# A change to a kernel

A Trainium2 kernel in raw Bass. Each change is traced through the code before it is run; then its result is given, and at the end why.

## The inputs

The reference program's inputs, by name, type and shape:

~~~text
x: float32 [64, 128, 256]
adj: int32 [64, 128, 128]
L0_gnn_ln1_g: float32 [256]
L0_gnn_ln1_b: float32 [256]
L0_gnn_ln2_g: float32 [256]
L0_gnn_ln2_b: float32 [256]
L0_gnn_wq: float32 [256, 256]
L0_gnn_bq: float32 [256]
L0_gnn_wk: float32 [256, 256]
L0_gnn_bk: float32 [256]
L0_gnn_wv: float32 [256, 256]
L0_gnn_bv: float32 [256]
L0_gnn_wo: float32 [256, 256]
L0_gnn_bo: float32 [256]
L0_gnn_w1: float32 [256, 1024]
L0_gnn_b1: float32 [1024]
L0_gnn_w2: float32 [1024, 256]
L0_gnn_b2: float32 [256]
L1_gnn_Wq: float32 [256, 256]
L1_gnn_Wk: float32 [256, 256]
L1_gnn_Wv: float32 [256, 256]
L1_gnn_Wo: float32 [256, 256]
L1_gnn_bo: float32 [256]
L1_gnn_gamma: float32 [256]
L1_gnn_beta: float32 [256]
~~~

## The kernel

This version passes the check below. Parts that the changes do not touch are left out, as marked.

~~~python
import concourse.bass as bass
from concourse import mybir
from contextlib import ExitStack
GRAPHS, NODES, D = 64, 128, 256
HEADS = 8
HD = D // HEADS
HIDDEN = 4 * D
PER = 4
GROUPS = GRAPHS // PER + 1
TOK = PER * NODES
KT = D // 128
HT = HIDDEN // 128
HPT = 128 // HD
WARM = 10
EPS = 1e-5
# ... lines 16 to 22 stand in the diff
def pairs(g):
    return range(size(g) // 2)
# ... lines 25 to 34 left out
def toks(g):
    return slice(0, NODES * size(g))
def of_pair(q):
    return slice(2 * q, 2 * q + 2)
def build(nc, x, adj, ln1_g, ln1_b, ln2_g, ln2_b, wq, bq, wk, bk, wv, bv, wo, bo, w1, b1, w2, b2,
# ... lines 40 to 48 left out
    with ExitStack() as ctx:
# ... lines 50 to 55 left out
        wq_p, wk_p, wv_p = (parts(n, [128, KT, D]) for n in ("wq", "wk", "wv"))
        wo_p = parts("wo", [128, KT, D])
        w1_p = parts("w1", [128, KT, HIDDEN])
        w2_p = parts("w2", [128, HT, D])
        qk1_p = parts("qk1", [128, KT, D])
        vo1_p = parts("vo1", [128, KT, D])
# ... lines 62 to 67 left out
        cols = {n: vec_cols[:, first_col[n]:first_col[n] + k] for n, _, k in vectors}
        ln1_gs = sb("ln1_gs", [128, KT])
        rows = {n: sb(n + "_r", [128, D]) for n in ("bo", "b2", "bo1", "gamma", "beta")}
        ident = sb("ident", [128, 128])
        minus_half = sb("minus_half", [128, PER])
        probe = sb("probe", [128, 1])
# ... lines 74 to 82 left out
        nx = sb("nx", [128, PER, D])
        nxT = parts("nxT", [128, KT, TOK])
# ... lines 85 to 94 left out
        x1_b2 = sb("x1_b2", [128, PER, D])
        n2T = parts("n2T", [128, KT, TOK])
        hT = parts("hT", [128, HT, TOK])
        x2 = sb("x2", [128, PER, D])
# ... lines 99 to 117 left out
        raw = {"wk": x1[:, 0:KT, :], "wq": x1[:, KT:2 * KT, :], "wv": square(pen1[:, :, :]),
               "wq1": x2[:, 0:KT, :], "wk1": x2[:, KT:2 * KT, :],
               "wv1": square(p1[:, :, :]), "wo1": square(p1T[:, :, :])}
# ... lines 121 to 127 stand in the diff
        def ln_of(n, g):
            return lns[4 if n == 3 and is_last(g) else n]
        bank = [ctx.enter_context(nc.psum_tensor(f"bank{i}", [128, 512], f32)) for i in range(8)]
        av_bank, wo_bank = 0, 1
        up_bank = (4, 5, 6, 7)
        down_bank = (4, 5)
        nx_bank, k_bank, q_bank, v_bank = (6, 7), (5, 6), (5, 4), (6, 5)
        x2_bank, t_bank, s1_bank, vo_bank = (7, 4), (7, 4), 5, (6, 7)
        p1_bank, av1_bank, n2_bank = 4, (6, 7), (6, 7)
# ... lines 137 to 147 stand in the diff
        adj_load = sem("adj_load")
        out_store = sem("out_store")
        dve_half, pool_ident = sem("dve_half"), sem("pool_ident")
        pe_cols, dve_cols = sem("pe_cols"), sem("dve_cols")
        act_hi, dve_lo = sem("act_hi"), sem("dve_lo")
        pe_shift, dve_shift = sem("pe_shift"), sem("dve_shift")
        pe_l1, pe_l1_mm = sem("pe_l1"), sem("pe_l1_mm")
        dve_l1, act_l1 = sem("dve_l1"), sem("act_l1")
# ... lines 156 to 160 left out
        pe_up, pe_down = sem("pe_up"), sem("pe_down")
# ... lines 162 to 164 left out
        act_nxT = sem("act_nxT")
        act_k, act_q, act_v = sem("act_k"), sem("act_q"), sem("act_v")
        act_p, act_pT = sem("act_p"), sem("act_pT")
        act_attn, act_wo, dve_wo = sem("act_attn"), sem("act_wo"), sem("dve_wo")
        act_n2T = sem("act_n2T")
        act_h, act_h_hi = sem("act_h"), sem("act_h_hi")
# ... lines 171 to 174 left out
        dve_nxT = sem("dve_nxT")
        dve_s, dve_r, dve_p = sem("dve_s"), sem("dve_r"), sem("dve_p")
        dve_pT, dve_attn, dve_x1 = sem("dve_pT"), sem("dve_attn"), sem("dve_x1")
        dve_n2T = sem("dve_n2T")
        dve_h = sem("dve_h")
# ... lines 180 to 182 left out
        dve_s1, dve_r1 = sem("dve_s1"), sem("dve_r1")
# ... lines 184 to 250 left out
        def _(pe):
            mm, tr = nc.tensor.matmul, nc.tensor.transpose
            def mm3(out, a, b, first=True, last=True):
                (a_hi, a_lo), (b_hi, b_lo) = a, b
                mm(out, a_hi, b_hi, start=first, stop=False)
                mm(out, a_hi, b_lo, start=False, stop=False)
                return mm(out, a_lo, b_hi, start=False, stop=last)
            def both(p, *index):
                return [part[index] for part in p]
            def nodes(b):
                return slice(128 * b, 128 * b + 128)
            def row(b):
                return slice(D * (b % 2), D * (b % 2) + D)
# ... lines 264 to 267 left out
            def shift_columns(dst, w, b, cols_out):
                for m in range(cols_out):
                    for t in range(KT):
                        last = mm(dst[:, m:m + 1], w(t, m), b[:, t:t + 1], start=(t == 0), stop=(t == KT - 1))
                return last
            def shifts_kq():
# ... lines 274 to 278 left out
                last.then_inc(pe_shift, 1)
            def shift_v():
                pe.wait_ge(w_load["wv"], 16)
                shift_columns(bank[5][:, 0:KT], lambda t, m: raw["wv"][:, t, nodes(m)],
                              cols["ln1_b"], KT).then_inc(pe_shift, 1)
            def shift_bo():
# ... lines 285 to 333 stand in the diff
                    pe.wait_ge(act_v, pair0(g) + 1)
                for t in range(KT):
                    last = mm3(bank[k_bank[m]][:, toks(g)], both(wk_p, ALL, t, nodes(m)), both(nxT, ALL, t, toks(g)),
                               t == 0, t == KT - 1)
                last.then_inc(pe_k, 1)
            def project_q(g, m, B=False):
                if m == 0:
# ... lines 341 to 346 stand in the diff
                last.then_inc(pe_q, 1)
# ... lines 348 to 356 stand in the diff
                if q == 0:
# ... lines 358 to 365 stand in the diff
                        part = slice(HD * r, HD * r + HD)
                        last = mm(bank[r][:, nodes(place)], qT[part, t, nodes(b)], kT[part, t, nodes(b)],
                                  start=True, stop=True, tile_position=(HD * r, 0))
                last.then_inc(pe_s, 1)
            def p_transpose(g, q):
                for r in range(HPT):
                    pe.wait_ge(dve_p, 4 * (pair0(g) + q) + r + 1)
                    for place in range(4):
                        last = tr(bank[r][:, nodes(place)], p_s[:, r, place, :], ident[:, :])
                    last.then_inc(pe_pT, 1)
            def attend(g, q):
# ... lines 377 to 385 left out
            def out_project(g, q):
# ... lines 387 to 394 left out
            def n2_transpose(g, P, B):
# ... lines 396 to 404 left out
            def mlp_up(g, j, A):
                if j == 0:
                    pe.wait_ge(dve_n2T, 2 * g + 2)
# ... lines 408 to 413 stand in the diff
                    pe.wait_ge(act_v, pair0(g + 1) + size(g + 1) // 2)
                elif j == 2:
                    pe.wait_ge(dve_y, graph0(g) - 2 if not isinstance(g, int) or g > 1 else graph0(g))
                elif j == 3:
                    pe.wait_ge(dve_y, graph0(g))
# ... lines 419 to 425 stand in the diff
                if q == 0:
                    pe.wait_ge(dve_h, HT * g + 5)
                for b in (2 * q, 2 * q + 1):
                    for j in range(HT):
                        if b == 0:
                            pe.wait_ge(dve_h, HT * g + j + 1)
                        last = mm3(bank[at("down", g)[q]][:, row(b)], both(hT, ALL, j, nodes(b)), both(w2_p, ALL, j),
                                   j == 0, j == HT - 1)
                last.then_inc(pe_down, 1)
            def x2_transpose(g):
                pe.wait_ge(dve_x2, pair0(g) + size(g) // 2)
                for t in range(KT):
                    for b in range(size(g)):
                        last = tr(bank[at("x2", g)[t]][:, nodes(b)], home("x2", g)[:, b, 128 * t:128 * t + 128], ident[:, :])
                    last.then_inc(pe_x2T, 1)
            def t_project(g):
# ... lines 442 to 448 left out
            def scores1(g, P):
# ... lines 450 to 453 left out
                for b in range(size(g)):
                    for t in range(KT):
                        last = mm(bank[at("s1", g)][:, nodes(b)], home("tT", g)[:, t, nodes(b)], home("x2T_f", g)[:, t, nodes(b)],
                                  start=(t == 0), stop=(t == KT - 1))
                last.then_inc(pe_s1, 1)
            def vo_project(g, q, A):
                if isinstance(g, int) and g == 0:
                    pe.wait_ge(dve_lo, SPLIT["vo1"])
                if A:
                    pe.wait_ge(dve_n2T, 2 * g + 3 + q)
                for b in (2 * q, 2 * q + 1):
                    for t in range(KT):
                        last = mm3(bank[at("vo", g)[q]][:, row(b)], both(home("x2T", g), ALL, t, nodes(b)), both(vo1_p, ALL, t),
                                   t == 0, t == KT - 1)
                last.then_inc(pe_vo, 1)
            def p1_transpose(g):
                pe.wait_ge(act_p1, graph0(g) + size(g))
                for b in range(size(g)):
                    last = tr(bank[at("p1", g)][:, nodes(b)], home("p1", g)[:, b, :], ident[:, :])
                last.then_inc(pe_p1T, 1)
            def attend1(g):
# ... lines 475 to 478 left out
                for q in pairs(g):
                    for b in (2 * q, 2 * q + 1):
                        last = mm(bank[at("av1", g)[q]][:, row(b)], home("p1T", g)[:, b, :], home("vo", g)[:, b, :], start=True, stop=True)
                    last.then_inc(pe_av1, 1)
# ... lines 483 to 494 stand in the diff
                if B:
                    mlp_up(gb, 4, A)
# ... lines 497 to 502 left out
                if A:
                    out_project(ga, 0)
                if B:
# ... lines 506 to 514 stand in the diff
                if B and size(gb) > 2:
                    mlp_down(gb, 1)
# ... lines 517 to 545 left out
                if P and size(gp) > 2:
                    if B:
                        pe.wait_ge(dve_s1, gb + 1)
# ... lines 549 to 554 stand in the diff
                p_transpose(ga, 0)
                mlp_up(gb, 4, True)
# ... lines 557 to 584 left out
            vector_columns()
            warm(3)
            norm_transpose(0)
            shifts_kq()
            pe.wait_ge(dve_nxT, 2)
            pe.wait_ge(dve_lo, SPLIT["wk"])
            project_k(0, 0)
            project_k(0, 1)
            pe.wait_ge(dve_lo, SPLIT["wq"])
            project_q(0, 0)
            project_q(0, 1)
            scores(0, 0)
            shift_v()
# ... lines 598 to 621 stand in the diff
            turn(GROUPS - 1, GROUPS - 2, GROUPS - 3)
            last_turn(GROUPS - 1, GROUPS - 2)
        @block.scalar
        def _(act):
            run = nc.scalar.activation
            for n, src, k in vectors[:4]:
                act.dma_start(vec_rows[first_col[n]:first_col[n] + k, :], src.rearrange("(t p) -> t p", p=128)).then_inc(vec_load, 16)
            def identity(dst, src, **kw):
                return run(dst, src, ACT.Identity, **kw)
# ... lines 631 to 640 left out
            def high_w2():
                act.wait_ge(w_load["w2"], 32)
                for i in range(2):
                    last = run(w2_p[0][:, 4 * i:4 * i + 4, :], w2_raw[i], ACT.Copy)
                last.then_inc(act_hi, 1)
            def layer1_high(k):
                w, scale = ((qk1_p, SCALE1), (vo1_p, 1.0))[k]
                act.wait_ge(pe_l1_mm, 1 + k)
                run(w[0][:, :, :], bank[l1_mm_bank[k]][:, :].rearrange("p (m d) -> p m d", m=KT), ACT.Copy,
                    scale=scale).then_inc(act_hi, 1)
            def l1_copy(i, n):
                act.wait_ge(pe_l1, 1 + i)
                run(l1_T[n], bank[l1_bank[i]][:, :].rearrange("p (c d) -> p c d", c=KT), ACT.Identity).then_inc(act_l1, 1)
# ... lines 654 to 664 stand in the diff
                run(qT[:, t, toks(g)], bank[q_bank[t]][:, toks(g)], ACT.Identity, bias=cols["bq"][:, t:t + 1]).then_inc(act_q, 1)
            def v_copy(g, q):
# ... lines 667 to 673 stand in the diff
                    last = run(bank[r][:, NODES * place:NODES * place + NODES], p_s[:, r, place, :], ACT.Exp, scale=-1.0,
                               bias=neg_max[:, r, place:place + 1], accum_out=psum[:, r, place:place + 1])
                last.then_inc(act_p, 1)
            def pT_copy(g, q, r):
                act.wait_ge(pe_pT, 4 * (pair0(g) + q) + r + 1)
                run(pT[:, r, :, :], bank[r][:, :].rearrange("p (h n) -> p h n", h=4), ACT.Identity).then_inc(act_pT, 1)
            def high_wo():
                act.wait_ge(w_load["wo"], 16)
                run(wo_p[0][:, :, :], raw["wo"], ACT.Copy).then_inc(act_wo, 1)
            def attn_high(g, q):
                act.wait_ge(pe_av, pair0(g) + q + 1)
                act.wait_ge(pe_wo, pair0(g) + q)
                identity(avT[0][:, :, :], bank[av_bank][:, :].rearrange("p (h n) -> p h n", h=4)).then_inc(act_attn, 1)
            def n2T_copy(g):
                for t in range(KT):
                    act.wait_ge(pe_n2T, 2 * g + t + 1)
# ... lines 690 to 696 stand in the diff
                identity(hT[0][:, j, toks(g)], h).then_inc(act_h_hi, 1)
            def x2T_copy(g):
                for t in range(KT):
                    act.wait_ge(pe_x2T, 2 * g + t + 1)
                    identity(home("x2T_f", g)[:, t, toks(g)], bank[at("x2", g)[t]][:, toks(g)]).then_inc(act_x2T, 1)
            def x2T_high(g):
                for t in range(KT):
                    act.wait_ge(act_x2T, 2 * g + t + 1)
                    identity(home("x2T", g)[0][:, t, toks(g)], home("x2T_f", g)[:, t, toks(g)]).then_inc(act_x2T_hi, 1)
            def t_copy(g):
                act.wait_ge(pe_t, 2 * g + 1)
                run(home("tT", g)[:, 0, toks(g)], bank[at("t", g)[0]][:, toks(g)], ACT.Identity).then_inc(act_t, 1)
            def exps1(g):
# ... lines 710 to 715 left out
            def vo_copy(g, q=0):
                act.wait_ge(pe_vo, pair0(g) + q + 1)
                run(home("vo", g)[:, of_pair(q), :], bank[at("vo", g)[q]][:, :].rearrange("p (b d) -> p b d", b=2), ACT.Identity).then_inc(act_vo, 1)
            def p1T_copy(g):
                act.wait_ge(pe_p1T, g + 1)
                run(home("p1T", g)[:, 0:size(g), :], bank[at("p1", g)][:, toks(g)].rearrange("p (b n) -> p b n", b=size(g)),
                    ACT.Identity).then_inc(act_p1T, 1)
            def turn(gp, ga, gb):
                P, A, B = gp is not None, ga is not None, gb is not None
# ... lines 725 to 735 left out
                if A:
                    attn_high(ga, 0)
                if B:
# ... lines 739 to 746 stand in the diff
                if P:
                    nxT_copy(gp)
# ... lines 749 to 775 left out
                if P:
                    exps(gp, 0, 1)
                    if size(gp) > 2:
# ... lines 779 to 784 stand in the diff
                gelu(gb, 1)
                pT_copy(ga, 0, 0)
# ... lines 787 to 815 left out
            act.wait_ge(dve_shift, 1)
            high("wq", wq_p, ln1_gs)
            high("wv", wv_p, cols["ln1_g"])
            act.wait_ge(dve_shift, 4)
            k_copy(0, 0)
            k_copy(0, 1)
            q_copy(0, 0)
            q_copy(0, 1)
# ... lines 824 to 852 stand in the diff
            turn(GROUPS - 1, GROUPS - 2, GROUPS - 3)
            last_turn(GROUPS - 1, GROUPS - 2)
        @block.vector
        def _(dve):
            V = nc.vector
            V.memset(minus_half[:, :], -0.5).then_inc(dve_half, 1)
            def low(dst, src, hi, gain=None):
                if gain is None:
                    return V.tensor_tensor(dst, src, hi.bitcast(f32), ALU.subtract)
                return V.scalar_tensor_tensor(out=dst, in0=src, scalar=gain, in1=hi.bitcast(f32),
                                              op0=ALU.mult, op1=ALU.subtract)
            def shifts_kq():
                dve.wait_ge(pe_shift, 1)
                V.tensor_tensor(cols["bk"], bank[2][:, 0:KT], cols["bk"], ALU.add).then_inc(dve_shift, 1)
                V.tensor_tensor(cols["bq"], bank[2][:, KT:2 * KT], cols["bq"], ALU.add).then_inc(dve_shift, 1)
                dve.wait_ge(dve_shift, 3)
                V.tensor_scalar(cols["bq"], cols["bq"], SCALE0, None, ALU.mult).then_inc(dve_shift, 1)
            def shift_v():
                dve.wait_ge(pe_shift, 2)
                V.tensor_tensor(cols["bv"], bank[5][:, 0:KT], cols["bv"], ALU.add).then_inc(dve_shift, 1)
                dve.wait_ge(dve_shift, 5)
                dve.wait_ge(dve_lo, SPLIT["wq"])
                V.tensor_copy(bv_cols, cols["bv"][:, :, None].to_broadcast([128, KT, 128])).then_inc(dve_shift, 1)
# ... lines 876 to 885 stand in the diff
                    last = low(w[1][:, t, :], raw[n][:, t, :], w[0][:, t, :], gain[:, t:t + 1])
                last.then_inc(dve_lo, 1)
            def low_w1(t):
                dve.wait_ge(act_hi, SPLIT["w1"])
                last = low(w1_p[1][:, t, :], w1_raw[t], w1_p[0][:, t, :], cols["ln2_g"][:, t:t + 1])
                if t == KT - 1:
                    last.then_inc(dve_lo, 1)
            def low_w2(i):
                dve.wait_ge(act_hi, SPLIT["w2"])
                last = low(w2_p[1][:, 4 * i:4 * i + 4, :], w2_raw[i], w2_p[0][:, 4 * i:4 * i + 4, :])
                if i == 1:
                    last.then_inc(dve_lo, 1)
            def l1_copy(i, n):
                dve.wait_ge(pe_l1, 1 + i)
                V.tensor_copy(l1_T[n], bank[l1_bank[i]][:, :].rearrange("p (c d) -> p c d", c=KT)).then_inc(dve_l1, 1)
            def l1_low(k, n, w, scale):
                dve.wait_ge(act_hi, SPLIT[n])
                low(w[1][:, :, :], bank[l1_mm_bank[k]][:, :].rearrange("p (m d) -> p m d", m=KT), w[0][:, :, :],
                    scale).then_inc(dve_lo, 1)
            def sums(n, g, src, graphs):
                for b in graphs:
                    V.bn_stats(ln_of(n, g)["stats"][:, b, :], src[:, b, :]).then_inc(ln_dve[n], 1)
            def moments(n, g):
# ... lines 909 to 911 left out
                for b in range(k):
                    V.bn_aggr(t["mv"][:, b, :], t["stats"][:, b, :]).then_inc(s, 1)
# ... lines 914 to 925 left out
            def sums1(g):
# ... lines 927 to 931 left out
            def norm1(g):
                if not (isinstance(g, int) and g < 2):
                    dve.wait_ge(pe_n2T, 2 * g - 2)
                normed(1, g, x_of(g), nx)
# ... lines 936 to 942 stand in the diff
                    dve.wait_ge(pool_bias, g + 1)
# ... lines 944 to 949 left out
            def divided(g, q, r):
# ... lines 951 to 956 left out
            def pT_copy(g, q, r):
                dve.wait_ge(pe_pT, 4 * (pair0(g) + q) + r + 1)
                V.tensor_copy(pT[:, r, :, :], bank[r][:, :].rearrange("p (h n) -> p h n", h=4)).then_inc(dve_pT, 1)
            def low_wo():
                dve.wait_ge(act_wo, 1)
                low(wo_p[1][:, :, :], raw["wo"], wo_p[0][:, :, :]).then_inc(dve_wo, 1)
            def attn_low(g, q):
                dve.wait_ge(act_attn, pair0(g) + q + 1)
                low(avT[1][:, :, :], bank[av_bank][:, :].rearrange("p (h n) -> p h n", h=4),
                    avT[0][:, :, :]).then_inc(dve_attn, 1)
            def residual1(g, q, B):
# ... lines 968 to 972 left out
                V.tensor_tensor(x1[:, of_pair(q), :], bank[wo_bank][:, :].rearrange("p (b d) -> p b d", b=2),
                                x_bo[:, of_pair(q), :], ALU.add).then_inc(dve_x1, 1)
            def sums2(g, q):
                dve.wait_ge(dve_x1, pair0(g) + q + 1)
                dve.sem_inc(stand_dve, 1)
                sums(2, g, x1, (2 * q, 2 * q + 1))
            def norm2(g):
                normed(2, g, x1, nx)
            def n2T_low(g):
                for t in range(KT):
                    dve.wait_ge(act_n2T, 2 * g + t + 1)
# ... lines 984 to 990 stand in the diff
                    dve.wait_ge(pool_x1b, g + 1)
                    if not is_last(g):
                        dve.wait_ge(dve_y, graph0(g))
                V.tensor_tensor(home("x2", g)[:, of_pair(q), :], bank[at("down", g)[q]][:, :].rearrange("p (b d) -> p b d", b=2),
                                x1_b2[:, of_pair(q), :], ALU.add).then_inc(dve_x2, 1)
            def x2T_low(g):
                for t in range(KT):
                    dve.wait_ge(act_x2T_hi, 2 * g + t + 1)
                    x_p = home("x2T", g)
                    low(x_p[1][:, t, toks(g)], bank[at("x2", g)[t]][:, toks(g)], x_p[0][:, t, toks(g)]).then_inc(dve_x2T, 1)
            def t_copy(g):
                dve.wait_ge(pe_t, 2 * g + 2)
                V.tensor_copy(home("tT", g)[:, 1, toks(g)], bank[at("t", g)[1]][:, toks(g)]).then_inc(dve_t, 1)
            def biased1(g):
# ... lines 1005 to 1011 left out
            def vo_copy(g, q=1):
                dve.wait_ge(pe_vo, pair0(g) + q + 1)
                V.tensor_copy(vo[:, of_pair(q), :], bank[at("vo", g)[q]][:, :].rearrange("p (b d) -> p b d", b=2)).then_inc(dve_vo, 1)
            def inverse_sums1(g):
                dve.wait_ge(act_p1, graph0(g) + size(g))
                V.reciprocal(rsum1[:, 0:size(g)], sum1[:, 0:size(g)]).then_inc(dve_r1, 1)
            def residual3(g, q):
# ... lines 1019 to 1048 left out
            def turn(gp, ga, gb, gc):
                P, A, B, C = gp is not None, ga is not None, gb is not None, gc is not None
# ... lines 1051 to 1086 left out
                        moments(2, ga)
                if A2:
# ... lines 1089 to 1096 stand in the diff
                if A2:
                    divided(ga, 1, 1)
# ... lines 1099 to 1137 left out
                        residual3(gb, q)
                if P:
# ... lines 1140 to 1145 stand in the diff
                pT_copy(ga, 0, 1)
                pT_copy(ga, 0, 3)
# ... lines 1148 to 1192 left out
            V.tensor_copy(vec_cols[:, :], bank[4][:, 0:COLS]).then_inc(dve_cols, 1)
            dve.wait_ge(dve_cols, 1)
            V.tensor_scalar(ln1_gs[:, :], cols["ln1_g"], SCALE0, None, ALU.mult).then_inc(dve_shift, 1)
# ... lines 1196 to 1198 left out
            low_weight("wq", wq_p, ln1_gs)
            shifts_kq()
# ... lines 1201 to 1240 stand in the diff
            turn(GROUPS - 1, GROUPS - 2, GROUPS - 3, GROUPS - 4)
            last_turn(GROUPS - 1, GROUPS - 2, GROUPS - 3)
        @block.gpsimd
        def _(pool):
            P = nc.gpsimd
            P.memset(ident[:, :], 0.0).then_inc(pool_ident, 1)
# ... lines 1247 to 1294 left out
                P.tensor_tensor(x_bo[:, 0:2, :], x_bo[:, 0:2, :], row_of("bo", 2), ALU.add).then_inc(pool_xbo, 1)
# ... lines 1296 to 1299 left out
                P.tensor_tensor(x_bo[:, 0:k, :], xs[:, 0:k, :], row_of("bo", k), ALU.add).then_inc(pool_xbo, 1)
# ... lines 1301 to 1322 left out
            def turn(gp, ga, gb, gc):
                P, A, B, C = gp is not None, ga is not None, gb is not None, gc is not None
# ... lines 1325 to 1403 left out
~~~

## The check

Each version is built for the chip and then run in the instruction-level simulator with its race detector on. The run must end, and the outputs must be finite and agree with the reference within bounds. A version can fail by a data race, a semaphore race, a deadlock, NaN or inf, wrong values, a read of memory that it has not written, or a refusal by the build. The simulator fills memory that was never written with NaN and refuses most reads of bytes that still belong to an earlier tile. The race detector takes semaphore waits and drains, with what follows from them, as order. Queue order serves between TensorE's matmuls and transposes, except in the row-tile case below; on another engine it does not order a compute instruction's write after an earlier compute instruction's read, whatever the distance. It also counts as data races, when nothing orders them, two engines on one PSUM bank and 32-partition quadrant, reads included; two matmuls from different row tiles of one tiling mode into one bank and quadrant; and two Pool instructions in which different Q7 cores both read or both write the same 16 partitions, the cores being counted from each operand's start partition. A wait on an engine's compute instruction covers its earlier compute instructions. Most reads of SBUF or PSUM bytes last written under another tensor's name are refused, padding included.

## Change 1, to the kernel above

~~~diff
--- before.py
+++ after.py
@@ -16,7 +16,7 @@
 SCALE0 = 1.0 / float(HD) ** 0.5
 SCALE1 = 1.0 / float(D) ** 0.5
 MASKED = -1.0e30
-SPLIT = {n: i + 1 for i, n in enumerate(("wk", "wq", "wv", "w1", "w2", "qk1", "vo1"))}
+SPLIT = {n: i + 1 for i, n in enumerate(("wk", "wq", "wv", "w1", "qk1", "w2", "vo1"))}
 ALL = slice(None)
 def size(g):
     return 2 if isinstance(g, int) and g in (0, GROUPS - 1) else PER
@@ -121,7 +121,7 @@
         raw["wo"] = kT[:, :, 2 * NODES:]
         w1_raw = (flat(x2T_f[:, :, :]), flat(tT[:, :, :]))
         w2_raw = (y[:, :, :], vo[:, :, :])
-        l1_T = {"wq1": x1_b2[:, 0:KT, :], "wk1": x1_b2[:, KT:2 * KT, :], "wv1": x2[:, 0:KT, :]}
+        l1_T = {"wq1": x1_b2[:, 0:KT, :], "wk1": x1_b2[:, KT:2 * KT, :], "wv1": x2[:, KT:2 * KT, :]}
         bv_cols = x1[:, KT, :].rearrange("p (t n) -> p t n", t=KT)
         lns = {n: dict(stats=sb(f"stats{n}", [128, PER, 6]), mv=sb(f"mv{n}", [128, PER, 2]),
                        ve=sb(f"ve{n}", [128, PER]), rstd=sb(f"rstd{n}", [128, PER])) for n in (1, 2, 3, 4)}
@@ -137,11 +137,20 @@
         usual_banks = dict(up=up_bank, down=down_bank, n2=n2_bank, x2=x2_bank, t=t_bank, s1=s1_bank, vo=vo_bank,
                            p1=p1_bank, av1=av1_bank)
         own_banks = dict(up=(0, 1, 2, 3), down=(0,), n2=(2, 3), x2=(2, 3), t=(2, 3), s1=1, vo=(0,), p1=3, av1=(2,))
-        l1_bank, l1_mm_bank = (5, 4, 5), (7, 5)
+        l1_bank, l1_mm_bank = (4, 7, 5), (7, 5)
+        first_banks = dict(nx=((6, 7), (4, 7)), n2=(4, 5))
         def at(n, g):
             if n == "n2" and isinstance(g, int) and g == 0:
-                return own_banks["n2"]
+                return first_banks["n2"]
+            if n == "nx":
+                return first_banks["nx"][g] if isinstance(g, int) and g < 2 else nx_bank
             return (own_banks if is_last(g) else usual_banks)[n]
+        def v_at(g, q):
+            return v_bank[0] if isinstance(g, int) and g == 1 else v_bank[q]
+        def up_place(g, j):
+            if isinstance(g, int) and g == 0:
+                return bank[up_bank[j // 2]][:, D * (j % 2):D * (j % 2) + D]
+            return bank[at("up", g)[j % 4]][:, toks(g)]
         w_load = {n: sem(f"{n}_load") for n in ("wk", "wq", "wv", "wo", "w1", "w2", "l1")}
         vec_load, row_load, bo_load = sem("vec_load"), sem("row_load"), sem("bo_load")
         x0_load, x_load = sem("x0_load"), sem("x_load")
@@ -285,49 +294,50 @@
                 pe.wait_ge(dve_shift, 6)
                 pe.wait_ge(w_load["wo"], 16)
                 for t in range(KT):
-                    last = mm(bank[4][:, 0:D], bv_cols[:, t, :], raw["wo"][:, t, :], start=(t == 0), stop=(t == KT - 1))
+                    last = mm(bank[5][:, 0:D], bv_cols[:, t, :], raw["wo"][:, t, :], start=(t == 0), stop=(t == KT - 1))
                 last.then_inc(pe_shift, 1)
             def shifts_up():
                 pe.wait_ge(w_load["w1"], 32)
-                shift_columns(bank[7], lambda t, m: w1_raw[t][:, nodes(m)], cols["ln2_b"], HT).then_inc(pe_shift, 1)
+                pe.wait_ge(act_v, 1)
+                shift_columns(bank[6], lambda t, m: w1_raw[t][:, nodes(m)], cols["ln2_b"], HT).then_inc(pe_shift, 1)
             def warm(k):
                 for _ in range(k):
                     mm(bank[0][:, 0:128], ident[:, :], ident[:, :], start=True, stop=True)
             def l1_transpose(i):
                 pe.wait_ge(w_load["l1"], L1_ALL)
-                pe.wait_ge(*((dve_shift, 6), (dve_shift, 7), (dve_l1, 1))[i])
+                if i < 2:
+                    pe.wait_ge(dve_nxT, 4)
+                else:
+                    pe.wait_ge(dve_h, 4)
                 for c in range(KT):
                     for r in range(KT):
                         last = tr(bank[l1_bank[i]][:, D * c + 128 * r:D * c + 128 * r + 128],
                                   raw[("wq1", "wk1", "wv1")[i]][:, r, 128 * c:128 * c + 128], ident[:, :])
                 last.then_inc(pe_l1, 1)
-            def l1_product(k):
+            def l1_product(k, m):
                 if k == 0:
+                    pe.wait_ge(act_l1, 2)
+                else:
                     pe.wait_ge(dve_l1, 1)
-                    pe.wait_ge(act_l1, 1)
-                else:
-                    pe.wait_ge(act_l1, 2)
-                    pe.wait_ge(dve_h, 6)
                 n, rhs = (("wq1", l1_T["wk1"]), ("wv1", raw["wo1"]))[k]
-                for m in range(KT):
-                    for c in range(KT):
-                        last = mm(bank[l1_mm_bank[k]][:, D * m:D * m + D], l1_T[n][:, c, 128 * m:128 * m + 128],
-                                  rhs[:, c, :], start=(c == 0), stop=(c == KT - 1))
-                last.then_inc(pe_l1_mm, 1)
+                for c in range(KT):
+                    last = mm(bank[l1_mm_bank[k]][:, D * m:D * m + D], l1_T[n][:, c, 128 * m:128 * m + 128],
+                              rhs[:, c, :], start=(c == 0), stop=(c == KT - 1))
+                if m == KT - 1:
+                    last.then_inc(pe_l1_mm, 1)
             def norm_transpose(g):
-                if isinstance(g, int) and g == 1:
-                    pe.wait_ge(act_v, 1)
-                    pe.wait_ge(dve_shift, 8)
+                if isinstance(g, int) and g == 2:
+                    pe.wait_ge(act_v, 3)
                 pe.wait_ge(ln_dve[1], ln_end(g))
                 for t in range(KT):
                     for b in range(size(g)):
-                        last = tr(bank[nx_bank[t]][:, nodes(b)], nx[:, b, 128 * t:128 * t + 128], ident[:, :])
+                        last = tr(bank[at("nx", g)[t]][:, nodes(b)], nx[:, b, 128 * t:128 * t + 128], ident[:, :])
                     last.then_inc(pe_nxT, 1)
             def project_k(g, m):
                 if isinstance(g, int) and g <= 2:
                     if g == 1:
                         pe.wait_ge(dve_nxT, 4)
-                        pe.wait_ge(act_l1, 2)
+                        pe.wait_ge(dve_shift, 7 + m)
                     elif g == 2:
                         pe.wait_ge(dve_lo, SPLIT["vo1"])
                 if m == 1 and not (isinstance(g, int) and g <= 1):
@@ -341,6 +351,8 @@
                     pe.wait_ge(act_k, 2 * g + 1)
                 elif B:
                     pe.wait_ge(dve_t, g - 1)
+                elif isinstance(g, int) and g == 1:
+                    pe.wait_ge(act_l1, 1)
                 for t in range(KT):
                     last = mm3(bank[q_bank[m]][:, toks(g)], both(wq_p, ALL, t, nodes(m)), both(nxT, ALL, t, toks(g)),
                                t == 0, t == KT - 1)
@@ -348,9 +360,11 @@
             def project_v(g, q):
                 if q == 0:
                     pe.wait_ge(dve_nxT, 2 * g + 2)
+                if isinstance(g, int) and g == 1:
+                    pe.wait_ge(*((act_k, 4), (dve_h, 6))[q])
                 for b in (2 * q, 2 * q + 1):
                     for t in range(KT):
-                        last = mm3(bank[v_bank[q]][:, row(b)], both(nxT, ALL, t, nodes(b)), both(wv_p, ALL, t),
+                        last = mm3(bank[v_at(g, q)][:, row(b)], both(nxT, ALL, t, nodes(b)), both(wv_p, ALL, t),
                                    t == 0, t == KT - 1)
                 last.then_inc(pe_v, 1)
             def scores(g, q):
@@ -358,8 +372,6 @@
                     pe.wait_ge(act_k, 2 * g + 2)
                     pe.wait_ge(act_q, 2 * g + 2)
                 pe.wait_ge(dve_x1, pair0(g) + q)
-                if isinstance(g, int) and g == 1:
-                    pe.wait_ge(dve_n2T, 2)
                 for place in range(4):
                     b, t = 2 * q + place // 2, place % 2
                     for r in range(HPT):
@@ -408,6 +420,11 @@
                 if is_last(g):
                     if j >= 4:
                         pe.wait_ge(dve_h, HT * g + j - 3)
+                elif isinstance(g, int) and g == 0:
+                    if j == 4:
+                        pe.wait_ge(act_v, 2)
+                    elif j == 6:
+                        pe.wait_ge(dve_lo, SPLIT["qk1"])
                 elif j == 0:
                     pe.wait_ge(act_p1T, g)
                 elif j == 1 and A:
@@ -419,7 +436,7 @@
                 elif j >= 4:
                     pe.wait_ge(dve_h, HT * g + j - 3)
                 for t in range(KT):
-                    last = mm3(bank[at("up", g)[j % 4]][:, toks(g)], both(w1_p, ALL, t, nodes(j)), both(n2T, ALL, t, toks(g)),
+                    last = mm3(up_place(g, j), both(w1_p, ALL, t, nodes(j)), both(n2T, ALL, t, toks(g)),
                                t == 0, t == KT - 1)
                 last.then_inc(pe_up, 1)
             def mlp_down(g, q):
@@ -483,12 +500,7 @@
             def turn(gp, ga, gb):
                 P, A, B = gp is not None, ga is not None, gb is not None
                 A2 = A and size(ga) > 2
-                first = isinstance(gb, int) and gb == 0
-                if first:
-                    pe.wait_ge(dve_lo, SPLIT["w1"])
                 for j in range(4):
-                    if first and j == 3:
-                        pe.wait_ge(dve_lo, SPLIT["qk1"])
                     mlp_up(gb, j, A)
                 if A:
                     p_transpose(ga, 0)
@@ -506,9 +518,6 @@
                     mlp_up(gb, 7, A)
                 if A2:
                     scores(ga, 1)
-                if first:
-                    l1_product(1)
-                    pe.wait_ge(dve_lo, SPLIT["w2"])
                 mlp_down(gb, 0)
                 if P:
                     norm_transpose(gp)
@@ -549,6 +558,39 @@
                     project_v(gp, 1)
                 if B:
                     attend1(gb)
+            def first_turn():
+                pe.wait_ge(dve_lo, SPLIT["w1"])
+                for j in range(HT):
+                    mlp_up(0, j, True)
+                p_transpose(1, 0)
+                attend(1, 0)
+                out_project(1, 0)
+                l1_transpose(2)
+                scores(1, 1)
+                project_v(1, 1)
+                pe.wait_ge(dve_lo, SPLIT["w2"])
+                mlp_down(0, 0)
+                norm_transpose(2)
+                l1_product(1, 0)
+                l1_product(1, 1)
+                project_v(2, 0)
+                x2_transpose(0)
+                project_k(2, 0)
+                p_transpose(1, 1)
+                project_k(2, 1)
+                attend(1, 1)
+                t_project(0)
+                out_project(1, 1)
+                project_q(2, 0)
+                project_q(2, 1, True)
+                scores1(0, True)
+                scores(2, 0)
+                n2_transpose(1, True, True)
+                pe.wait_ge(dve_s1, 1)
+                project_v(2, 1)
+                vo_project(0, 0, True)
+                p1_transpose(0)
+                attend1(0)
             def last_turn(ga, gb):
                 for j in range(4):
                     mlp_up(gb, j, True)
@@ -598,24 +640,23 @@
             pe.wait_ge(dve_lo, SPLIT["wv"])
             project_v(0, 0)
             shift_bo()
+            norm_transpose(1)
             shifts_up()
-            l1_transpose(0)
-            norm_transpose(1)
-            l1_transpose(1)
-            p_transpose(0, 0)
-            attend(0, 0)
-            l1_transpose(2)
-            out_project(0, 0)
             project_k(1, 0)
             project_k(1, 1)
-            n2_transpose(0, False, False)
+            l1_transpose(0)
+            p_transpose(0, 0)
+            l1_transpose(1)
+            attend(0, 0)
             project_q(1, 0)
+            out_project(0, 0)
             project_q(1, 1)
+            l1_product(0, 0)
             scores(1, 0)
             project_v(1, 0)
-            project_v(1, 1)
-            l1_product(0)
-            turn(2, 1, 0)
+            n2_transpose(0, False, False)
+            l1_product(0, 1)
+            first_turn()
             turn(3, 2, 1)
             with pe.Fori(3, GROUPS - 2) as g:
                 turn(g + 1, g, g - 1)
@@ -654,11 +695,13 @@
             def nxT_copy(g):
                 for t in range(KT):
                     act.wait_ge(pe_nxT, 2 * g + t + 1)
-                    identity(nxT[0][:, t, toks(g)], bank[nx_bank[t]][:, toks(g)]).then_inc(act_nxT, 1)
+                    identity(nxT[0][:, t, toks(g)], bank[at("nx", g)[t]][:, toks(g)]).then_inc(act_nxT, 1)
             def k_copy(g, t):
                 act.wait_ge(pe_k, 2 * g + t + 1)
                 if t == 0:
                     act.wait_ge(pe_s, pair0(g))
+                    if isinstance(g, int) and g == 1:
+                        act.wait_ge(dve_wo, 1)
                 run(kT[:, t, toks(g)], bank[k_bank[t]][:, toks(g)], ACT.Identity, bias=cols["bk"][:, t:t + 1]).then_inc(act_k, 1)
             def q_copy(g, t):
                 act.wait_ge(pe_q, 2 * g + t + 1)
@@ -667,7 +710,7 @@
                 act.wait_ge(pe_v, pair0(g) + q + 1)
                 act.wait_ge(pe_av, pair0(g) - 1 if q == 0 and not (isinstance(g, int) and g < 2) else pair0(g))
                 identity(v[:, of_pair(q), :, :],
-                         bank[v_bank[q]][:, :].rearrange("p (b h d) -> p b h d", b=2, h=HEADS)).then_inc(act_v, 1)
+                         bank[v_at(g, q)][:, :].rearrange("p (b h d) -> p b h d", b=2, h=HEADS)).then_inc(act_v, 1)
             def exps(g, q, r):
                 act.wait_ge(dve_s, 4 * (pair0(g) + q) + r + 1)
                 for place in range(4):
@@ -690,7 +733,7 @@
                     identity(n2T[0][:, t, toks(g)], bank[at("n2", g)[t]][:, toks(g)]).then_inc(act_n2T, 1)
             def gelu(g, j):
                 act.wait_ge(pe_up, HT * g + j + 1)
-                h = bank[at("up", g)[j % 4]][:, toks(g)]
+                h = up_place(g, j)
                 run(h, h, ACT.Gelu, bias=cols["b1"][:, j:j + 1]).then_inc(act_h, 1)
                 act.wait_ge(act_h, HT * g + j + 1)
                 act.wait_ge(pe_down, pair0(g))
@@ -739,8 +782,6 @@
                     for j in range(5, HT):
                         gelu(gb, j)
                     run(probe[:, :], minus_half[:, 0:1], ACT.Exp)
-                if isinstance(gb, int) and gb == 0:
-                    layer1_high(1)
                 if A2:
                     for r in range(HPT):
                         exps(ga, 1, r)
@@ -779,6 +820,44 @@
                         v_copy(gp, 1)
                     exps(gp, 0, 2)
                     exps(gp, 0, 3)
+            def first_turn():
+                run(probe[:, :], minus_half[:, 0:1], ACT.Gelu)
+                gelu(0, 0)
+                pT_copy(1, 0, 0)
+                pT_copy(1, 0, 2)
+                gelu(0, 1)
+                gelu(0, 2)
+                attn_high(1, 0)
+                for j in range(3, HT):
+                    gelu(0, j)
+                run(probe[:, :], minus_half[:, 0:1], ACT.Exp)
+                v_copy(1, 1)
+                exps(1, 1, 0)
+                exps(1, 1, 1)
+                nxT_copy(2)
+                exps(1, 1, 2)
+                layer1_high(1)
+                exps(1, 1, 3)
+                x2T_copy(0)
+                x2T_high(0)
+                pT_copy(1, 1, 0)
+                pT_copy(1, 1, 2)
+                v_copy(2, 0)
+                k_copy(2, 0)
+                attn_high(1, 1)
+                k_copy(2, 1)
+                t_copy(0)
+                q_copy(2, 0)
+                q_copy(2, 1)
+                exps1(0)
+                n2T_copy(1)
+                exps(2, 0, 0)
+                v_copy(2, 1)
+                exps(2, 0, 1)
+                vo_copy(0)
+                p1T_copy(0)
+                exps(2, 0, 2)
+                exps(2, 0, 3)
             def last_turn(ga, gb):
                 run(probe[:, :], minus_half[:, 0:1], ACT.Gelu)
                 gelu(gb, 0)
@@ -824,29 +903,29 @@
             high_wo()
             exps(0, 0, 0)
             v_copy(0, 0)
-            for r in range(1, HPT):
-                exps(0, 0, r)
+            exps(0, 0, 1)
+            nxT_copy(1)
+            exps(0, 0, 2)
+            exps(0, 0, 3)
+            k_copy(1, 0)
+            k_copy(1, 1)
             pT_copy(0, 0, 0)
-            nxT_copy(1)
             pT_copy(0, 0, 2)
+            l1_copy(0, "wq1")
             l1_copy(1, "wk1")
             attn_high(0, 0)
             high_w1()
-            l1_copy(2, "wv1")
-            high_w2()
-            k_copy(1, 0)
-            k_copy(1, 1)
-            n2T_copy(0)
             q_copy(1, 0)
             q_copy(1, 1)
+            high_w2()
             exps(1, 0, 0)
+            n2T_copy(0)
+            layer1_high(0)
             exps(1, 0, 1)
             v_copy(1, 0)
-            v_copy(1, 1)
             exps(1, 0, 2)
             exps(1, 0, 3)
-            layer1_high(0)
-            turn(2, 1, 0)
+            first_turn()
             turn(3, 2, 1)
             with act.Fori(3, GROUPS - 2) as g:
                 turn(g + 1, g, g - 1)
@@ -876,10 +955,10 @@
             def shift_bo():
                 dve.wait_ge(pe_shift, 3)
                 dve.wait_ge(bo_load, 16)
-                V.tensor_tensor(rows["bo"][:, :], bank[4][:, 0:D], rows["bo"][:, :], ALU.add).then_inc(dve_shift, 1)
+                V.tensor_tensor(rows["bo"][:, :], bank[5][:, 0:D], rows["bo"][:, :], ALU.add).then_inc(dve_shift, 1)
             def shifts_up():
                 dve.wait_ge(pe_shift, 4)
-                V.tensor_tensor(cols["b1"], bank[7][:, 0:HT], cols["b1"], ALU.add).then_inc(dve_shift, 1)
+                V.tensor_tensor(cols["b1"], bank[6][:, 0:HT], cols["b1"], ALU.add).then_inc(dve_shift, 1)
             def low_weight(n, w, gain):
                 dve.wait_ge(act_hi, SPLIT[n])
                 for t in range(KT):
@@ -936,7 +1015,7 @@
             def nxT_low(g):
                 for t in range(KT):
                     dve.wait_ge(act_nxT, 2 * g + t + 1)
-                    low(nxT[1][:, t, toks(g)], bank[nx_bank[t]][:, toks(g)], nxT[0][:, t, toks(g)]).then_inc(dve_nxT, 1)
+                    low(nxT[1][:, t, toks(g)], bank[at("nx", g)[t]][:, toks(g)], nxT[0][:, t, toks(g)]).then_inc(dve_nxT, 1)
             def biased(g, q, r):
                 dve.wait_ge(pe_s, pair0(g) + q + 1)
                 if q == 0 and r == 0:
@@ -984,7 +1063,7 @@
                     low(n2T[1][:, t, toks(g)], bank[at("n2", g)[t]][:, toks(g)], n2T[0][:, t, toks(g)]).then_inc(dve_n2T, 1)
             def h_low(g, j):
                 dve.wait_ge(act_h_hi, HT * g + j + 1)
-                low(hT[1][:, j, toks(g)], bank[at("up", g)[j % 4]][:, toks(g)], hT[0][:, j, toks(g)]).then_inc(dve_h, 1)
+                low(hT[1][:, j, toks(g)], up_place(g, j), hT[0][:, j, toks(g)]).then_inc(dve_h, 1)
             def residual2(g, q):
                 dve.wait_ge(pe_down, pair0(g) + q + 1)
                 if q == 0:
@@ -1089,8 +1168,6 @@
                     biased(ga, 1, 1)
                     biased(ga, 1, 2)
                     biased(ga, 1, 3)
-                    if isinstance(gb, int) and gb == 0:
-                        l1_low(1, "vo1", vo1_p, 1.0)
                     divided(ga, 1, 0)
                 if B:
                     residual2(gb, 0)
@@ -1140,6 +1217,56 @@
                     divided(gp, 0, 1)
                     divided(gp, 0, 2)
                     divided(gp, 0, 3)
+            def first_turn():
+                divided(1, 0, 0)
+                divided(1, 0, 1)
+                sums1(2)
+                divided(1, 0, 2)
+                divided(1, 0, 3)
+                moments(1, 2)
+                h_low(0, 0)
+                pT_copy(1, 0, 1)
+                pT_copy(1, 0, 3)
+                h_low(0, 1)
+                h_low(0, 2)
+                attn_low(1, 0)
+                h_low(0, 3)
+                h_low(0, 4)
+                residual1(1, 0, True)
+                sums2(1, 0)
+                l1_copy(2, "wv1")
+                for j in range(5, HT):
+                    h_low(0, j)
+                biased(1, 1, 0)
+                norm1(2)
+                for r in range(1, HPT):
+                    biased(1, 1, r)
+                residual2(0, 0)
+                divided(1, 1, 0)
+                nxT_low(2)
+                divided(1, 1, 1)
+                l1_low(1, "vo1", vo1_p, 1.0)
+                divided(1, 1, 2)
+                x2T_low(0)
+                divided(1, 1, 3)
+                pT_copy(1, 1, 1)
+                pT_copy(1, 1, 3)
+                attn_low(1, 1)
+                residual1(1, 1, True)
+                sums2(1, 1)
+                moments(2, 1)
+                t_copy(0)
+                norm2(1)
+                biased1(0)
+                biased(2, 0, 0)
+                n2T_low(1)
+                for r in range(1, HPT):
+                    biased(2, 0, r)
+                inverse_sums1(0)
+                divided(2, 0, 0)
+                residual3(0, 0)
+                for r in range(1, HPT):
+                    divided(2, 0, r)
             def last_turn(ga, gb, gc):
                 sums3(gc)
                 h_low(gb, 0)
@@ -1201,40 +1328,36 @@
             low_weight("wv", wv_p, cols["ln1_g"])
             sums1(1)
             moments(1, 1)
+            low_wo()
             biased(0, 0, 0)
             shift_v()
-            for r in range(1, HPT):
-                biased(0, 0, r)
+            biased(0, 0, 1)
+            norm1(1)
+            biased(0, 0, 2)
+            biased(0, 0, 3)
             shift_bo()
-            low_wo()
-            norm1(1)
-            divided(0, 0, 0)
+            nxT_low(1)
             shifts_up()
-            divided(0, 0, 1)
-            divided(0, 0, 2)
-            divided(0, 0, 3)
+            for r in range(HPT):
+                divided(0, 0, r)
             pT_copy(0, 0, 1)
             pT_copy(0, 0, 3)
-            l1_copy(0, "wq1")
-            nxT_low(1)
+            low_w1(0)
             attn_low(0, 0)
-            low_w1(0)
+            low_w1(1)
             residual1(0, 0, False)
             sums2(0, 0)
             moments(2, 0)
+            low_w2(0)
             norm2(0)
-            low_w1(1)
+            biased(1, 0, 0)
+            biased(1, 0, 1)
             n2T_low(0)
-            for r in range(HPT):
-                biased(1, 0, r)
-            divided(1, 0, 0)
-            low_w2(0)
-            divided(1, 0, 1)
-            divided(1, 0, 2)
+            l1_low(0, "qk1", qk1_p, SCALE1)
+            biased(1, 0, 2)
+            biased(1, 0, 3)
             low_w2(1)
-            divided(1, 0, 3)
-            l1_low(0, "qk1", qk1_p, SCALE1)
-            turn(2, 1, 0, None)
+            first_turn()
             turn(3, 2, 1, 0)
             with dve.Fori(3, GROUPS - 2) as g:
                 turn(g + 1, g, g - 1, g - 2)
~~~

### Trace

1. The hunks in diff order.
 - `SPLIT` swaps "w2" and "qk1": w1=4, qk1=5, w2=6, vo1=7. It indexes both `act_hi` and `dve_lo`.
 - `l1_T["wv1"]` moves to `x2[:, KT:2 * KT, :]`.
 - Banks: `l1_bank` becomes (4, 7, 5), and `first_banks`, `v_at` and `up_place` are new.
 - PE helpers: the `shift_bo` product goes to bank 5 and `shifts_up` to bank 6 with a wait on `act_v`. `l1_transpose`, `l1_product(k, m)`, `norm_transpose`, `project_k`, `project_q`, `project_v`, `scores` and `mlp_up` get new waits and places.
 - PE order: `turn` loses its `first` branches, `first_turn` is new, and the prologue is reordered.
 - ACT: `nxT_copy`, `k_copy`, `v_copy` and `gelu` use the new places, `first_turn` is added and the prologue is reordered.
 - DVE: `shift_bo`, `shifts_up`, `nxT_low` and `h_low` use the new places, `first_turn` is added and the prologue is reordered.

2. `SPLIT` on the `dve_lo` side. Is the DVE order consistent with it? After wk, wq and wv (3), `low_w1(1)` increments at `t == KT - 1`, giving 4. `low_w2(0)` gives no increment, since it increments only for `i == 1`. `l1_low(0, "qk1", ...)` gives 5 and `low_w2(1)` gives 6. In `first_turn`, `l1_low(1, "vo1", ...)` gives 7. These match w1=4, qk1=5, w2=6, vo1=7, so the PE waits on `dve_lo` mean what their names say.

3. `SPLIT` on the `act_hi` side. The new ACT prologue runs `high_w1()`, `q_copy(1, 0)`, `q_copy(1, 1)`, `high_w2()`, `exps(1, 0, 0)`, `n2T_copy(0)`, `layer1_high(0)`. `high_w2` increments `act_hi` once at its end, and `layer1_high` increments once. The body of `high_w1` is left out, but its count follows from the passing code. There `low_w2` waited for 5 and `l1_low(0)` for 6, with ACT order w1, w2, qk1, so the count before `high_w2` is 4. If it were 5, the old wait for 6 would have been met before `layer1_high(0)` wrote qk1. The new counts are therefore 5 after `high_w2` and 6 only after `layer1_high(0)`.

4. The waits are now `dve.wait_ge(act_hi, SPLIT["w2"])`, value 6, in `low_w2`, and `dve.wait_ge(act_hi, SPLIT[n])`, value 5, in `l1_low(0, "qk1")`. Taken alone, the second could pass after `high_w2` only. In DVE order `low_w2(0)` comes first and asks for 6, so by the time `l1_low(0)` runs, `layer1_high(0)` has finished. The low wait value does not expose qk1 itself.

5. Can the wait for 6 in `low_w2(0)` be met? It needs `layer1_high(0)`. On ACT that instruction stands behind `exps(1, 0, 0)`, which starts with `act.wait_ge(dve_s, 4 * (pair0(g) + q) + r + 1)`. With `size(0) == 2`, `pair0(1)` is 1, so the wait is for `dve_s >= 5`. Graph group 0 has one pair and four calls `biased(0, 0, r)`, which account for 4. The fifth comes from `biased(1, 0, 0)`.

6. Where does `biased(1, 0, 0)` stand on DVE? The new order is `low_w1(1)`, `residual1(0, 0, False)`, `sums2(0, 0)`, `moments(2, 0)`, `low_w2(0)`, `norm2(0)`, `biased(1, 0, 0)`. The DVE stream stops at `low_w2(0)` before it reaches that call. The increment line of `biased` is in a left-out part, but `dve_s` is a DVE-named semaphore and the passing `exps` depends on that call for its `p_s` and `neg_max`.
 The cycle is: DVE at `low_w2(0)` waits for `act_hi` 6; ACT at `exps(1, 0, 0)` waits for `dve_s` 5; `dve_s` 5 stands behind `low_w2(0)`.

7. A second path checks this. `layer1_high(0)` waits for `pe_l1_mm >= 1`, posted by `l1_product(0, 1)` at `m == KT - 1`. PE issues that after `n2_transpose(0, False, False)`, which transposes `nx` as normalised by `norm2(0)`. `norm2(0)` also stands behind `low_w2(0)`. The wait line of `n2_transpose` is left out, yet the first cycle does not need it. The Trainium skill's architecture page says that each engine has its own instruction stream and that engines synchronise only through semaphores, so DVE does not go around a blocked wait.

8. Is the stopping point reached at all? PE prologue: `norm_transpose(1)` targets banks (4, 7) after `ln_dve[1]`. `shifts_up` waits for `act_v` 1 from `v_copy(0, 0)`, which ACT runs after `exps(0, 0, 0)`; that needs only `biased(0, 0, 0)`. `shift_bo` on bank 5 precedes `project_k(1, 0)`, which waits for `dve_shift` 7, and `project_k(1, 1)` waits for 8 before writing bank 6. DVE posts these as 7 and 8 before its `divided` calls. `k_copy(1, 0)` waits for `dve_wo`, from `low_wo()` early on DVE. These close.

9. `l1_transpose(0)` and `(1)` write banks 4 and 7 after `dve_nxT` 4, so the `nxT_low(1)` reads of those banks are over. `project_q(1, 0)` into bank 5 follows `act_k` 3, and `project_q(1, 1)` into bank 4 waits for `act_l1` 1. `l1_product(0, 0)` into bank 7 waits for `act_l1` 2, after the copy out of bank 7. These places are ordered.

10. `l1_T["wv1"]` at `x2[:, KT:2 * KT, :]` overlays raw "wk1". Its writer `l1_copy(2)` waits for `pe_l1` 3, which covers the earlier transposes of wk1. `residual2(0, 0)` writes only `x2[:, 0:2, :]`, so it leaves the copied wv1 alone. The later places in `first_turn` lie past the stop and cannot be met first.

11. Weighing: the `act_hi` cycle of steps 5 and 6 does not depend on timing. It follows from three fixed stream orders and the value 6 for `SPLIT["w2"]`. A data race before that point was not found in the printed prologue. The expected result is that DVE, ACT and then PE stand still in the prologue, and the run does not end.

Verdict before the run: it deadlocks (chance of passing: 3 in 100).

### Result

The version deadlocked.

~~~text
DeadlockException: Deadlock detected!
simulate(): machine quiescent with 34 timeline(s) still parked — deadlock:
  core 0 I-2773: parked on SemWait { wait: SyncWait { sync_type: semaphore, id: 167, ant_name: Some("dve_s"), wait_mode: sem_ge_imm, wait_value: Some(5), wait_reg: None }, receive_overhead_ns: 8 }
  core 0 I-3710: parked on SemWait { wait: SyncWait { sync_type: semaphore, id: 118, ant_name: Some("act_hi"), wait_mode: sem_ge_imm, wait_value: Some(6), wait_reg: None }, receive_overhead_ns: 7 }
[cut]
~~~

## Trying a fix

Step 6 found the cycle: ACT I-2773 wants `dve_s` 5, and DVE I-3710 wants `act_hi` 6. The printed message is cut. `act_hi` needs its own numbering, leaving `dve_lo` order intact. Separately, `up_place` pairs columns in one bank without waiting for both engines; mended too.

~~~diff
--- before.py
+++ after.py
@@ -18,4 +18,5 @@
 MASKED = -1.0e30
 SPLIT = {n: i + 1 for i, n in enumerate(("wk", "wq", "wv", "w1", "qk1", "w2", "vo1"))}
+HIGH = {n: i + 1 for i, n in enumerate(("wk", "wq", "wv", "w1", "w2", "qk1", "vo1"))}
 ALL = slice(None)
 def size(g):
@@ -148,4 +149,8 @@
         def v_at(g, q):
             return v_bank[0] if isinstance(g, int) and g == 1 else v_bank[q]
+        def up_count(g, j):
+            if isinstance(g, int) and g == 0:
+                return 2 * (j // 2) + 2
+            return HT * g + j + 1
         def up_place(g, j):
             if isinstance(g, int) and g == 0:
@@ -733,5 +738,5 @@
                     identity(n2T[0][:, t, toks(g)], bank[at("n2", g)[t]][:, toks(g)]).then_inc(act_n2T, 1)
             def gelu(g, j):
-                act.wait_ge(pe_up, HT * g + j + 1)
+                act.wait_ge(pe_up, up_count(g, j))
                 h = up_place(g, j)
                 run(h, h, ACT.Gelu, bias=cols["b1"][:, j:j + 1]).then_inc(act_h, 1)
@@ -971,5 +976,5 @@
                     last.then_inc(dve_lo, 1)
             def low_w2(i):
-                dve.wait_ge(act_hi, SPLIT["w2"])
+                dve.wait_ge(act_hi, HIGH["w2"])
                 last = low(w2_p[1][:, 4 * i:4 * i + 4, :], w2_raw[i], w2_p[0][:, 4 * i:4 * i + 4, :])
                 if i == 1:
@@ -979,5 +984,5 @@
                 V.tensor_copy(l1_T[n], bank[l1_bank[i]][:, :].rearrange("p (c d) -> p c d", c=KT)).then_inc(dve_l1, 1)
             def l1_low(k, n, w, scale):
-                dve.wait_ge(act_hi, SPLIT[n])
+                dve.wait_ge(act_hi, HIGH[n])
                 low(w[1][:, :, :], bank[l1_mm_bank[k]][:, :].rearrange("p (m d) -> p m d", m=KT), w[0][:, :, :],
                     scale).then_inc(dve_lo, 1)
@@ -1063,5 +1068,5 @@
                     low(n2T[1][:, t, toks(g)], bank[at("n2", g)[t]][:, toks(g)], n2T[0][:, t, toks(g)]).then_inc(dve_n2T, 1)
             def h_low(g, j):
-                dve.wait_ge(act_h_hi, HT * g + j + 1)
+                dve.wait_ge(act_h_hi, up_count(g, j))
                 low(hT[1][:, j, toks(g)], up_place(g, j), hT[0][:, j, toks(g)]).then_inc(dve_h, 1)
             def residual2(g, q):
~~~

`low_w2(0)` now waits for 5, which `high_w2` posts before `exps(1, 0, 0)`, and `l1_low(0)` waits for 6. The second mend makes `gelu` and `h_low` wait for both column blocks of a bank in group 0, where PE, ACT and DVE otherwise meet unordered. The printed streams show no cycle through these waits. The left-out pool and residual waits, tuned to the old order, remain the chief risk. Chance of passing: 72 in 100.

The patched version passed the check.

The run confirms that the deadlock is gone; no chip ran it. The new numbering cures it and keeps the change. The waits for a bank's two blocks keep two engines off one bank, such as `gelu(0, 0)` beside `mlp_up(0, 1)`; no run tested them alone. "ACT I-2773" and "DVE I-3710" are likely readings: the message prints no engine. `low_weight` and `low_w1` still index `act_hi` by `SPLIT`, harmlessly, since their numbers agree in both tables.

## Why change 1 failed

The deciding rule is from the code: a counting wait must use the producer's order of increments. Before the change ACT and DVE finished these parts in one order, so one table served both semaphores. A chip would hang too: the Trainium skill's page on hangs lists unsatisfiable waits as a cause.

The trace in hindsight. The forecast was right, and by the real cause. Steps 5 and 6 decided it, on the count of `act_hi` from step 3. Step 1 is wrong in a detail: it lists `scores` among the helpers that get new waits and places, while the diff only takes away its wait for `dve_n2T` 2. It also says that `k_copy` uses a new place, while `k_copy` keeps `k_bank` and only gains the wait for `dve_wo`. Step 11 counts three stream orders, but the cycle needs only two, those of DVE and ACT.

Step 3 inferred the left-out body of `high_w1` from the passing order, and step 6 inferred the `dve_s` increment in the left-out body of `biased`. The results agree with both. Step 7 rested on the left-out wait of `n2_transpose` and was not needed.

Step 10 looked at `l1_copy(2)` and `residual2(0, 0)` and left the rest of `first_turn` unexamined. There `up_place(0, 0)` and `up_place(0, 1)` share bank 4, and the failing `gelu(0, 0)` waits only for `pe_up` 1, so `mlp_up(0, 1)` may write that bank meanwhile. That race lies past the stop, and no run showed it: the patched version already carries the waits of `up_count` against it.

To carry over. When one table of counts serves two semaphores raised by different engines, and a change reorders one engine's work, recount each semaphore from its own producer's order. Then follow any raised wait value to the instruction that posts it and see what that one waits for.
